# A change to a kernel

A Trainium2 kernel in Tile for eight cores. Each change is traced through the code before it is run; then its result is given, and at the end why.

## The inputs

From the reference program:

~~~python
kernel_name = 'mk_macaron_d1_jaxref_r8_d9d753'
~~~

The reference program's inputs, by name, type and shape, before any split over the cores:

~~~text
L0_attn_x: bfloat16 [32, 256, 128]
L0_attn_Wq: bfloat16 [128, 128]
L0_attn_Wk: bfloat16 [128, 128]
L0_attn_Wv: bfloat16 [128, 128]
L0_attn_Wo: bfloat16 [128, 128]
L0_attn_bo: bfloat16 [128]
L0_ffn_ln1_g: bfloat16 [128]
L0_ffn_ln1_b: bfloat16 [128]
L0_ffn_Wqkv: bfloat16 [128, 384]
L0_ffn_Wproj: bfloat16 [128, 128]
L0_ffn_ln2_g: bfloat16 [128]
L0_ffn_ln2_b: bfloat16 [128]
L0_ffn_Wgate: bfloat16 [128, 8]
L0_ffn_W1: bfloat16 [8, 128, 512]
L0_ffn_b1: bfloat16 [8, 512]
L0_ffn_W2: bfloat16 [8, 512, 128]
L0_ffn_b2: bfloat16 [8, 128]
~~~

## The kernel

This version passes the check below. Parts that the changes do not touch are left out, as marked.

~~~python
import math
import ml_dtypes
import numpy as np
import concourse.bass as bass
from concourse import mybir
from concourse.kernels.custom_comms.mesh import tile_mesh_allgather_device
dt = mybir.dt
AF = mybir.ActivationFunctionType
ALU = mybir.AluOpType
AX = mybir.AxisListType
F32, F16, BF16 = dt.float32, dt.float16, dt.bfloat16
GROUP = [list(range(8))]
EPS = 1e-5
CAPACITY = 2048.0
def input_shard_spec():
    return {}
def _f32_consts():
    p = np.arange(128)
    f = (p % 64) // 8 % 4
    inv = (1.0 / 10000.0 ** (np.arange(0, 8, 2, dtype=np.float32) / np.float32(8.0))).astype(np.float32)
    ang = np.arange(256, dtype=np.float32)[None, :] * inv[f][:, None]
    cos, sin = np.cos(ang), np.sin(ang)
    sc = np.float32(1.0 / math.sqrt(8.0))
    expw = np.tile(8.0 - np.arange(8, dtype=np.float32), (128, 1))
    return np.concatenate([cos * sc, sin * sc, cos, sin, expw], axis=1).astype(np.float32)
def _bf16_consts():
    p = np.arange(128)
    ident = np.eye(128)
    tri = (p[:, None] <= p[None, :]).astype(np.float64)
    ones = np.ones((128, 128))
    return np.concatenate([ident, tri, ones], axis=1).astype(ml_dtypes.bfloat16)
BIG = 60000.0
def _f16_consts():
    sel = np.zeros((128, 4, 2, 64))
    for hp in range(2):
        sel[48 + hp, :, hp, :] = 1.0
    r = np.arange(64)
    sel[64:, :, :] = BIG * np.eye(64)[:, None, None, :]
    tq = np.zeros((128, 64))
    tk = np.zeros((128, 64))
    tq[64:] = -BIG * (r[None, :] < r[:, None])
    tk[64:] = -BIG * (r[None, :] > r[:, None])
    return np.concatenate([sel.reshape(128, 512), tq, tk], axis=1).astype(np.float16)
# ... lines 44 to 46 left out
    def __init__(self, prio, gen, t, last):
        self.prio, self.gen, self.t, self.last, self.req = prio, gen, t, last, None
class Order:
    HOP, TABLE, BIAS = 0.2, 1.3, 0.15
    def __init__(self, tokens):
        self.free = {"pe": 0.0, "act": 0.0, "dve": 0.0, "pool": 0.0, "sp": 0.0}
        self.tokens = {k: [(0.0, f"{k}{i}") for i in range(n)] for k, n in tokens.items()}
        self.procs, self.cur, self.table = [], None, None
    def spawn(self, prio, gen):
        c = self.cur
        p = Proc(prio, gen, c.t if c else 0.0, c.last if c else None)
        self.procs.append(p)
        self.step(p, None)
    def step(self, p, value):
        keep, self.cur = self.cur, p
        try:
            p.req = p.gen.send(value)
        except StopIteration:
            self.procs.remove(p)
        self.cur = keep
    def delay(self, d):
        self.cur.t += d
    def fire(self, ev):
        ev.t = self.cur.t
    def put(self, token):
        self.tokens[token.rstrip("0123456789")].append((self.cur.t, token))
    def run(self):
        while self.procs:
            moved = True
            while moved:
                moved = False
                for p in list(self.procs):
                    if isinstance(p.req, Event) and p.req.t is not None:
                        p.t = max(p.t, p.req.t)
                        p.req = None
                        self.step(p, None)
                        moved = True
            best = None
            for p in self.procs:
                if p.req is None or isinstance(p.req, Event):
                    continue
                fastest = None
                for opt in p.req if isinstance(p.req, list) else (p.req,):
                    eng, d, tok, table = (opt + (None, None))[:4]
                    start = max(p.t + (0.0 if p.last == eng else self.HOP), self.free[eng])
                    if tok:
                        if not self.tokens[tok]:
                            continue
                        start = max(start, min(self.tokens[tok])[0] + self.HOP)
                    end = start + d + (self.BIAS if eng == "dve" else 0.0)
                    if fastest is None or end < fastest[0]:
                        fastest = (end, start, eng, d, tok, table)
                if fastest and (best is None or (fastest[1], p.prio) < best[0]):
                    best = ((fastest[1], p.prio), p) + fastest[2:]
            if best is None:
                assert not self.procs, [(p.prio, p.gen.__name__) for p in self.procs]
                return
            (start, _), p, eng, d, tok, table = best
            if table and table != self.table:
                self.table = table
                d += self.TABLE
            got = eng
            if tok:
                got = min(self.tokens[tok])
                self.tokens[tok].remove(got)
                got = got[1]
            p.t = self.free[eng] = start + d
            p.last = eng
            self.step(p, got)
def kernel(tc, ins, outs):
    nc = tc.nc
    V, S, G, T = nc.vector, nc.scalar, nc.gpsimd, nc.tensor
    out = outs[0]
    PS = bass.MemoryType.PSUM
    cf_d = nc.inline_tensor(_f32_consts(), name="cf32")
    cb_d = nc.inline_tensor(_bf16_consts(), name="cbf16")
    rk_d = nc.inline_tensor(
        np.repeat((np.arange(8)[None, :] < np.arange(8)[:, None]).astype(np.float32), 8, axis=1), name="rkmask"
    )
    ch_d = nc.inline_tensor(_f16_consts(), name="cf16")
    with (
        tc.manual_schedule(engines={mybir.EngineType.PE, mybir.EngineType.Activation, mybir.EngineType.DVE, mybir.EngineType.Pool}),
        tc.tile_pool(name="const", bufs=1) as cp,
        tc.tile_pool(name="state", bufs=1) as sp,
        tc.tile_pool(name="work", bufs=1) as wp,
        tc.tile_pool(name="small", bufs=3) as mp,
        tc.tile_pool(name="psum", bufs=1, space=PS) as psp,
    ):
        cb = cp.tile([128, 128 * 3], BF16, name="cb")
        nc.scalar.dma_start(out=cb[:], in_=cb_d[:, :])
        xin = [cp.tile([128, 4, 128], BF16, name=f"xin{j}") for j in range(2)]
        pid = nc.sync.partition_id()
        def load_x(j):
            xd = ins["L0_attn_x"][bass.ds(pid * 2 + 16 * j, 2), :, :].rearrange("b (q p) d -> p (b q) d", p=128)
            nc.sync.dma_start(out=xin[j][:], in_=xd)
        load_x(0)
        rows = cp.tile([36, 128], BF16, name="rows")
        for i, k in enumerate(["L0_ffn_ln1_g", "L0_ffn_ln1_b", "L0_ffn_ln2_g", "L0_ffn_ln2_b"]):
            nc.sync.dma_start(out=rows[32 + i : 33 + i, :], in_=ins[k][:].rearrange("(o d) -> o d", o=1))
        nc.sync.dma_start(out=rows[0:32, :], in_=ins["L0_ffn_b1"][:, :].rearrange("e (c f) -> (e c) f", f=128))
        wqkv = cp.tile([128, 384], BF16, name="wqkv")
        nc.scalar.dma_start(out=wqkv[:], in_=ins["L0_ffn_Wqkv"][:, :])
        ch = cp.tile([128, 640], F16, name="ch")
        nc.scalar.dma_start(out=ch[:], in_=ch_d[:, :])
        cf = cp.tile([128, 1024 + 8], F32, name="cf")
        nc.scalar.dma_start(out=cf[:], in_=cf_d[:, :])
        load_x(1)
        wproj = cp.tile([128, 128], BF16, name="wproj")
        nc.sync.dma_start(out=wproj[:], in_=ins["L0_ffn_Wproj"][:, :])
        wg = cp.tile([128, 8], BF16, name="wg")
        nc.sync.dma_start(out=wg[:], in_=ins["L0_ffn_Wgate"][:, :])
        bo = cp.tile([1, 128], BF16, name="bo")
        wa = cp.tile([128, 4, 128], BF16, name="wa")
        b2 = cp.tile([32, 4, 128], BF16, name="b2")
        rkm = cp.tile([128, 64], F32, name="rkm")
        w1 = cp.tile([128, 8, 512], BF16, name="w1")
        w2 = cp.tile([128, 8, 4, 128], BF16, name="w2")
        def load_rest():
            for e in range(0, 8, 2):
                yield ("sp", 1.0)
                nc.sync.dma_start(
                    out=w1[:, e : e + 2, :], in_=ins["L0_ffn_W1"][e : e + 2, :, :].rearrange("e d f -> d e f")
# ... lines 169 to 174 left out
            G.memset(b2[:], 0.0)
            yield ("sp", 3.0)
            for t in range(4):
                nc.sync.dma_start(out=b2[8 * t : 8 * t + 8, t, :], in_=ins["L0_ffn_b2"][:, :])
            nc.sync.dma_start(out=rkm[:], in_=rk_d[bass.ds(pid, 1), :].to_broadcast([128, 64]))
            yield ("sp", 2.5)
            for i, k in enumerate(["L0_attn_Wq", "L0_attn_Wk", "L0_attn_Wv", "L0_attn_Wo"]):
                nc.sync.dma_start(out=wa[:, i, :], in_=ins[k][:, :])
            nc.sync.dma_start(out=bo[:], in_=ins["L0_attn_bo"][:].rearrange("(o d) -> o d", o=1))
            O.delay(2.0)
            yield ("pool", 1.5)
            for j in range(2):
# ... lines 187 to 196 left out
        qd = [cp.tile([128, 2, 8, 256], F16, name=f"qd{j}") for j in range(3)]
        kz = [cp.tile([128, 8, 4, 2, 64], F16, name=f"kz{j}") for j in range(3)]
        kd = [cp.tile([128, 2, 8, 256], F16, name=f"kd{j}") for j in range(3)]
        qz = [cp.tile([128, 8, 4, 2, 64], F16, name=f"qz{j}") for j in range(3)]
        zsel = ch[:, 0:512].rearrange("p (o c) -> p o c", o=1).to_broadcast([128, 8, 512])
        def clear_copy(d):
            G.memset(d[:, 1, :, :].rearrange("p a t -> p (a t)").bitcast(F32), 0.0)
        def set_mask(eng, d, c0):
            m = ch[:, c0 : c0 + 64].rearrange("p (o c) -> p o c", o=1).to_broadcast([128, 32, 64])
            eng(d[:, 0, :, :].rearrange("p a (b t) -> p (a b) t", t=64), m)
        def set_select(eng, d):
            eng(d[:].rearrange("p a b h t -> p (a b h t)").rearrange("p (u c) -> p u c", c=512), zsel)
        nhalf = cp.tile([128, 8], F32, name="nhalf")
        V.memset(nhalf[:], -0.5)
        euler = cp.tile([128, 32], F32, name="euler")
        V.memset(euler[:], math.e)
        for d in (kd[0], kd[1]):
            clear_copy(d)
        id16 = cp.tile([128, 128], F16, name="id16")
        V.tensor_copy(id16[:], idb)
        id32 = cp.tile([128, 128], F32, name="id32")
        V.tensor_copy(id32[:], idb)
        scr = [nc.dram_tensor(f"scr{i}", [2, 2, 3, 8, 8, 256], F16) for i in range(12)]
        mscr = [nc.dram_tensor(f"mscr{i}", [2, 8, 4, 64], F16) for i in range(12)]
        vz = [cp.tile([128, 2, 4, 8, 18], F16, name=f"vz{j}") for j in range(2)]
        prob = [cp.tile([128, 6 * 512], F16, name=f"prob{i}") for i in range(2)]
        cols = cp.tile([128, 36], F32, name="cols")
        b1c = cols[:, 0:32].rearrange("p (e c) -> p e c", e=8)
        g1c, be1c, g2c, be2c = (cols[:, 32 + i : 33 + i] for i in range(4))
        perm = lambda a: a.rearrange("p (h i c) -> p h i c", h=2, i=8)
        wqr = cp.tile([128, 4, 128], BF16, name="wqr")
        wvf = cp.tile([128, 128], BF16, name="wvf")
        wap = cp.tile([128, 2, 128], BF16, name="wap")
        wv5 = wqkv[:].rearrange("p (c h s i) -> p s h i c", h=2, s=3, i=8)
        O = Order({"m": 2, "st": 3, "mx": 2, "po": 1, "front": 2, "ln": 2, "wv": 2})
        table = lambda n: [Event() for _ in range(n)]
        ready_m, ready_s, ready_v, ready_w = table(3), table(3), Event(), Event()
        fed, sent_hi, sent, loaded, filled, max_done, maxed, score_done = (table(12) for _ in range(8))
        valued = table(12)
        def bank(tok, shape, dtype=F32):
            return psp.tile(shape, dtype, tag=tok, name=tok)
        def prepare():
            O.delay(3.5)
            yield ("dve", 0.6)
            set_mask(V.tensor_copy, kd[0], 576)
            O.delay(2.0)
            tok = yield ("pe", 0.2, "m")
            prow = bank(tok, [128, 36], BF16)
            T.transpose(prow[:], rows[:], idb[0:36, 0:36])
            yield ("dve", 0.1)
            V.tensor_copy(cols[:], prow[:])
            prow = None
            O.put(tok)
            for j in (1, 0):
                yield ("dve", 0.9)
                r = perm(wqr[:, 2 * j + 1, :])
                for hp in range(2):
                    V.tensor_copy(perm(wqr[:, 2 * j, :])[:, hp, :, :], wv5[:, j, hp, :, :])
                    V.tensor_scalar(
# ... lines 256 to 281 left out
            set_mask(V.tensor_copy, qd[0], 512)
            yield ("act", 3.5)
            set_select(S.copy, kz[0])
            O.fire(ready_s[0])
            yield ("pool", 2.4)
            clear_copy(qd[1])
            clear_copy(kd[2])
            yield ("dve", 0.6)
            set_mask(V.tensor_copy, qd[1], 512)
            yield ("act", 3.5)
            set_select(S.copy, kz[1])
            O.fire(ready_s[1])
            yield ("pool", 4.0)
            set_mask(G.tensor_copy, kd[2], 576)
            yield ("act", 3.5)
            set_select(S.copy, qz[2])
            O.fire(ready_m[2])
            yield ("pool", 6.0)
            clear_copy(qd[2])
            set_mask(G.tensor_copy, qd[2], 512)
            for t_ in prob:
                G.memset(t_[:, 2048:3072].bitcast(F32), 0.0)
            yield ("act", 3.5)
            set_select(S.copy, kz[2])
            O.fire(ready_s[2])
        x = [sp.tile([128, 4, 128], F32, name=f"x{j}") for j in range(2)]
        xn = [sp.tile([128, 4, 128], F32, name=f"xn{j}") for j in range(2)]
        h2 = [sp.tile([128, 512], F16, name=f"h2_{j}") for j in range(2)]
        h2lo = [sp.tile([128, 512], F16, name=f"h2lo_{j}") for j in range(2)]
        saved = sp.tile([128, 8, 4, 128], F16, name="saved")
        def stats(src, double, k):
            yield ("dve", 0.4)
            st = wp.tile([128, 2, 6], F32, tag="bst" + k, name="bst")
            mv = wp.tile([128, 2, 2], F32, tag="mv" + k, name="mv")
            ve = wp.tile([128, 2, 2], F32, tag="ve" + k, name="ve")
            r = wp.tile([128, 2, 2], F32, tag="r" + k, name="r")
            for t in range(2):
                V.bn_stats(st[:, t, :], src[:, t, :])
            O.delay(0.1)
            yield ("dve", 0.15)
            for t in range(2):
                V.bn_aggr(mv[:, t, :], st[:, t, :])
            O.delay(0.1)
            yield ("dve", 0.15)
            V.tensor_scalar(out=ve[:, 0, :], in0=mv[:, :, 1], scalar1=EPS, scalar2=None, op0=ALU.add)
            if double:
                V.tensor_scalar(
                    out=ve[:, 1, :], in0=mv[:, :, 1], scalar1=1.0 + EPS, scalar2=EPS * EPS, op0=ALU.mult, op1=ALU.add
                )
            n = 2 if double else 1
            yield ("pool", 0.98 if double else 0.66)
            G.tensor_tensor(
                out=r[:, 0:n, :], in0=ve[:, 0:n, :], in1=nhalf[:, 0 : 2 * n].rearrange("p (a t) -> p a t", t=2), op=ALU.pow
            )
            return mv, r, ve[:, 1, :]
        def normalize(dst, src, mv, r, vec, k):
            yield ("dve", 0.1)
            nm = wp.tile([128, 2], F32, tag="nmr" + k, name="nmr")
            V.scalar_tensor_tensor(out=nm[:], in0=mv[:, :, 0], scalar=-1.0, in1=r, op0=ALU.mult, op1=ALU.mult)
            vec = (yield [("act", 0.78), ("dve", 0.6)]) == "dve"
            for t in range(2):
                if vec:
# ... lines 344 to 349 left out
        def turned(src, d32, gcol, bcol, vec):
            tok = yield ("pe", 0.3, "m")
            p = bank(tok, [128, 256])
            for t in range(2):
                T.transpose(p[:, 128 * t : 128 * t + 128], src[:, t, :], id32[:])
            vec = (yield [("act", 0.47), ("dve", 0.45)]) == "dve"
            if vec:
                if gcol is not None:
                    V.tensor_scalar(out=d32[:], in0=p[:], scalar1=gcol, scalar2=bcol, op0=ALU.mult, op1=ALU.add)
                else:
                    V.tensor_copy(d32[:], p[:])
            elif gcol is not None:
                S.activation(d32[:], p[:], AF.Identity, bias=bcol, scale=gcol)
            else:
                S.copy(d32[:], p[:])
            p = None
            O.put(tok)
        copy_on = {"dve": V.tensor_copy, "act": S.copy, "pool": G.tensor_copy}
        def split(hi, lo, d32, vec):
            copy_on[(yield [("dve", 0.2), ("act", 0.28)])](hi, d32[:])
            (V if (yield [("dve", 0.35), ("pool", 0.65)]) == "dve" else G).tensor_tensor(out=lo, in0=d32[:], in1=hi, op=ALU.subtract)
        SC = 1.0 / math.sqrt(8.0)
        GATHER = 8.0
        flat = lambda a: a.rearrange("p (o f) -> p o f", o=1)
        def front(A, b, vec):
# ... lines 375 to 378 left out
            src = A["src"][j][:, 2 * bb : 2 * bb + 2, :]
            k = yield ("dve", 0.0, "front")
            W = lambda shape, dtype, tag: wp.tile(shape, dtype, tag=tag + k, name=tag)
            mv, r, w_ = yield from stats(src, rope, k)
            xh = xn[j][:, 2 * bb : 2 * bb + 2, :] if rope else W([128, 2, 128], F32, "xh")
            yield from normalize(xh, src, mv, r[:, 1 if rope else 0, :], vec, k)
            if rope:
                A["scale"][b] = mp.tile([128, 2], F32, tag=f"scale{b}", name="scale")
# ... lines 387 to 391 left out
            yield from turned(xh, d32, g1c if rope else None, be1c, vec)
            h16, hlo = W([128, 256], F16, "h16"), W([128, 256], F16, "hlo")
            yield from split(h16[:], hlo[:], d32, vec)
            hl = W([128, 2, 3, 256], F16, "hl")
            sd = scr[idx]
            def send(w, a, b_):
                for hp in range(2):
                    yield ("sp", 0.5)
                    nc.sync.dma_start(
                        out=sd[w, hp, a:b_, :, :, :].rearrange("s i c t -> (i c) s t"),
                        in_=hl[64 * hp : 64 * hp + 64, w, a:b_, :],
                    )
            def lower(w, hi32, f):
                lo = hl[:, w, 1 if w else 2, :]
                if f is not None:
                    yield ("dve", 0.34)
                    V.scalar_tensor_tensor(out=lo, in0=hi32[0][:, w, :], scalar=f, in1=hl[:, w, 0, :], op0=ALU.mult, op1=ALU.subtract)
                else:
                    e_ = V if (yield [("dve", 0.35), ("pool", 0.65)]) == "dve" else G
                    e_.tensor_tensor(out=lo, in0=hi32, in1=hl[:, w, 0, :], op=ALU.subtract)
                copy_on[(yield [("dve", 0.13), ("pool", 0.35), ("act", 0.28)])](hl[:, w, 2 if w else 1, :], hl[:, w, 0, :])
# ... lines 413 to 437 left out
            else:
# ... lines 439 to 444 left out
                for w in (1, 0):
                    f = 1.0 if w else SC
                    if (yield [("dve", 0.33), ("act", 0.28)]) == "dve":
                        V.tensor_scalar(out=hl[:, w, 0, :], in0=p[:, w, :], scalar1=f, scalar2=None, op0=ALU.mult)
                    else:
# ... lines 450 to 452 left out
                def rest(tok):
                    for w in (1, 0):
                        yield from lower(w, held, 1.0 if w else SC)
                        if w == 0:
                            held.clear()
                            O.put(tok)
                        yield gate[w]
                        yield from send(w, 1, 3)
                        O.fire(gate[2 + w])
                O.spawn(O.cur.prio, rest(tok))
                for w in (1, 0):
                    yield from send(w, 0, 1)
# ... lines 465 to 468 left out
            if idx < 4:
                yield ready_v
            tok = yield ("pe", 0.15, "m")
            pv = bank(tok, [128, 2, 128])
            for t in range(2):
# ... lines 474 to 476 left out
            for hp in range(2):
                for kp in range(2):
                    copy_on[(yield [("dve", 0.2), ("act", 0.16)])](
                        vz[j][64 * hp : 64 * hp + 64, bb, kp::2, :, 9 * hp : 9 * hp + 8],
                        pv[64 * kp : 64 * kp + 64, :, :].rearrange("p k (c h i) -> p k c h i", h=2, i=8)[:, :, :, hp, :],
                    )
            pv = None
            O.put(tok)
            O.fire(valued[idx])
            for w in (1, 0):
                yield gate[2 + w]
            O.fire(sent[idx])
            O.put(k)
        def loads(idx):
            yield sent_hi[idx]
# ... lines 492 to 494 left out
            yield ready_m[n]
            O.delay(1.6)
            for hp in range(2):
                yield ("sp", 0.4)
                nc.sync.dma_start(
                    out=kd[n][8 * hp : 8 * hp + 8, :, :, :].rearrange("p c a t -> p c (a t)"),
                    in_=flat(sd[1, hp, 0, :, :, :].rearrange("i c t -> i (c t)")).to_broadcast([8, 2, 2048]),
                )
                yield ("sp", 0.55)
                nc.sync.dma_start(
                    out=qz[n][8 * hp : 8 * hp + 8, :, :, hp, :],
                    in_=sd[0, hp, 0, :, :, :].rearrange("i c (b t) -> i c b t", b=4),
                )
            O.delay(2.0)
            O.fire(loaded[idx])
        def loads_s(idx):
            yield sent[idx]
            yield loaded[idx]
            if idx >= 3:
                yield score_done[idx - 3]
            n, sd = idx % 3, scr[idx]
            yield ready_s[n]
            O.delay(1.6)
            yield ("sp", 0.4)
            nc.sync.dma_start(
                out=qd[n][0:48, :, :, :].rearrange("p c a t -> p c (a t)"),
                in_=flat(sd[0, :, :, :, :, :].rearrange("h s i c t -> (h s i) (c t)")).to_broadcast([48, 2, 2048]),
            )
            for hp in range(2):
                yield ("sp", 0.55)
                nc.sync.dma_start(
                    out=kz[n][24 * hp : 24 * hp + 24, :, :, hp, :],
                    in_=sd[1, hp, :, :, :, :].rearrange("s i c (b t) -> (s i) c b t", b=4),
                )
            O.delay(2.2)
            O.fire(filled[idx])
        def maxima():
            for idx in range(12):
                yield loaded[idx]
                raw = mp.tile([128, 2, 5, 8], F32, tag="raw", name="raw")
                box = []
                for n in range(10):
                    tok = yield ("pe", 0.27, "mx")
                    O.cur.prio = 10 * idx
                    O.spawn(10 * idx, reduce_bank(tok, idx, n, max_bank(tok, idx, n), raw, box))
                O.fire(max_done[idx])
        def max_bank(tok, idx, n):
            m_ = idx % 3
            gg, p = divmod(n, 5)
            mx = bank(tok, [128, 512])
            jobs = [(p, 3, 0), (p, 2, 256), (p, 0, 448)] if p < 4 else [(c, 1, 128 * c) for c in range(4)]
            for x_, (c, i, o) in enumerate(jobs):
                c += 4 * gg
                lw = qz[m_][:, c, i, :, :].rearrange("p h t -> p (h t)")
                if i:
                    T.matmul(
                        mx[:, o : o + 64 * i], lw, kd[m_][:, 1, c, 0 : 64 * i], start=x_ == 0, stop=False
                    )
                t0 = 64 * i
                T.matmul(
                    mx[:, o + 64 * i : o + 64 * i + 64], lw, kd[m_][:, 0, c, t0 : t0 + 64],
                    start=False, stop=x_ == len(jobs) - 1,
                )
            return mx
        def reduce_bank(tok, idx, n, mx, raw, box):
            gg, p = divmod(n, 5)
            yield ("dve", 0.6)
            V.tensor_reduce(
                out=raw[:, gg, p, :], in_=mx[:].rearrange("p (s k) -> p s k", k=64), axis=AX.X, op=ALU.max, negate=True
            )
            mx = None
            O.put(tok)
            box.append(n)
            if len(box) < 10:
                return
            O.delay(0.1)
            yield ("dve", 0.4)
            nm = mp.tile([128, 2, 4, 4], F16, tag="nm", name="nm")
            V.tensor_copy(nm[:, :, :, 0], raw[:, :, 0:4, 7])
            V.tensor_reduce(out=nm[:, :, :, 3], in_=raw[:, :, 0:4, 0:4], axis=AX.X, op=ALU.min)
            V.tensor_reduce(out=nm[:, :, :, 2], in_=raw[:, :, 0:4, 4:7], axis=AX.X, op=ALU.min)
            V.tensor_reduce(
                out=nm[:, :, :, 1], in_=raw[:, :, 4, :].rearrange("p g (c s) -> p g c s", s=2), axis=AX.X, op=ALU.min
            )
            ms = mscr[idx]
            tok = yield ("pe", 0.1, "m")
            pn = bank(tok, [32, 128], F16)
            T.transpose(pn[:], nm[:].rearrange("p g c i -> p (g c i)"), id16[:])
            e_ = yield [("act", 0.16), ("dve", 0.13)]
            nmT = wp.tile([32, 128], F16, tag=f"nmT{idx % 6}", name="nmT")
            copy_on[e_](nmT[:], pn[:])
            pn = None
            O.put(tok)
            if idx >= 3:
                yield score_done[idx - 3]
            yield ready_s[idx % 3]
            yield ("pool", 0.55)
            G.dma_start(
                out=ms[:, :, :, :].rearrange("h c i q -> (c i) h q"), in_=nmT[:].rearrange("p (h q) -> p h q", h=2)
            )
            O.delay(1.7)
            yield ("pool", 0.55)
            G.dma_start(
                out=qd[idx % 3][48:50, :, :, :].rearrange("p c a t -> p c (a t)"),
                in_=flat(ms[:, :, :, :].rearrange("h c i q -> h (c i q)")).to_broadcast([2, 2, 2048]),
            )
            O.delay(2.6)
            O.fire(maxed[idx])
        def score_bank(tok, idx, gg, p):
            m_ = idx % 3
            st = bank(tok, [128, 512])
            if p < 4:
                jobs = [(p, 0, 0, 1, 0), (p, 0, 1, 3, 64), (p, 1, 2, 2, 256), (p, 2, 2, 1, 384), (p, 2, 3, 1, 448)]
            else:
                jobs = [(c, kb, kb, 1, 128 * c + 32 * (kb - 1)) for c in range(4) for kb in (1, 3)]
            for x_, (c, kb, qb, n, o) in enumerate(jobs):
                c += 4 * gg
                t0 = 64 * qb
                T.matmul(
                    st[:, o : o + 64 * n], kz[m_][:, c, kb, :, :].rearrange("p h t -> p (h t)"),
                    qd[m_][:, 0 if kb == qb else 1, c, t0 : t0 + 64 * n], start=x_ == 0, stop=x_ == len(jobs) - 1,
                )
            return st
        def exp_bank(tok, st, p, pr, box, done):
            yield ("act", 0.48, None, "exp")
            if p < 4:
                S.activation(pr[:, 512 * p : 512 * p + 512], st[:], AF.Exp)
            else:
                zp = pr[:, 2048:3072].rearrange("p (s z q) -> p s z q", z=2, q=64)
                S.activation(zp[:, :, 1, :], st[:].rearrange("p (s q) -> p s q", q=64), AF.Exp)
            st = None
            O.put(tok)
            box.append(p)
            if len(box) == 5:
                O.fire(done)
        def pv_pair(b, gg, p, pr, po):
            j, bb = divmod(b, 2)
            c = 4 * gg + p
            o, z = 512 * p, 2048 + 256 * p
            first = c == 0
            for qt, kb, o_ in (
                (0, 0, o), (0, 1, z), (1, 0, o + 128), (1, 1, o + 256), (1, 2, o + 384), (1, 3, z + 128),
            ):
                T.matmul(
                    po[:, qt, c, :], pr[:, o_ : o_ + 128], vz[j][:, bb, kb, c, :], start=first, stop=c == 7 and kb == 3,
                )
                first = False
        used = [[Event(), Event()]]
        def scores(A):
            expd = [[Event(), Event()] for _ in range(4)]
            weighed = table(8)
            O.spawn(O.cur.prio, weigh(A, expd, weighed))
            before = A["before"]
            if before is not None:
                yield before
            for b in range(4):
# ... lines 651 to 684 left out
        def weigh_end(A, b, tok, po):
# ... lines 686 to 688 left out
            rl = wp.tile([128, 2, 16, 1], F32, tag="rl" + k, name="rl")
# ... lines 690 to 692 left out
            on = wp.tile([128, 2, 16, 8], F16, tag="on" + k, name="on")
# ... lines 694 to 701 left out
            oT = wp.tile([128, 256], F16, tag="oT" + k, name="oT")
# ... lines 703 to 717 left out
        def tl(tag, dtype=F32):
            return mp.tile([128, 4, 8], dtype, tag=tag, name=tag)
        bc = lambda a: a.rearrange("p (t o) -> p t o", o=1).to_broadcast([128, 4, 8])
        ew = expw.rearrange("p (o e) -> p o e", o=1).to_broadcast([128, 4, 8])
        def onehot(src, mxv, tag):
# ... lines 723 to 730 left out
            wm = mp.tile([128, 4], F32, tag=tag + "m", name=tag + "m")
# ... lines 732 to 738 left out
        def route(j, box, tok, mkb, ge, exp_ok):
# ... lines 740 to 746 left out
            mx1 = mp.tile([128, 4], F32, tag="mx1", name="mx1")
# ... lines 748 to 754 left out
            def power():
                if exp_ok():
                    yield ("act", 0.12)
                    S.activation(ee[:], ex[:], AF.Exp)
                else:
                    yield ("pool", 5.5)
                    G.tensor_tensor(out=ee[:], in0=euler[:].rearrange("p (t e) -> p t e", t=4), in1=ex[:], op=ALU.pow)
                O.fire(powered)
# ... lines 763 to 769 left out
            mx2 = mp.tile([128, 4], F32, tag="mx2", name="mx2")
# ... lines 771 to 774 left out
            mkb[j] = mp.tile([128, 4, 8], BF16, tag=f"mkb{j}", name="mkb")
            V.tensor_tensor(out=mkb[j][:], in0=oh1[:], in1=oh2[:], op=ALU.add)
            def gates():
                yield powered
                yield ("dve", 0.1)
                sm = mp.tile([128, 4], F32, tag="sm", name="sm")
# ... lines 781 to 783 left out
                rs_ = mp.tile([128, 4], F32, tag="rs_", name="rs_")
# ... lines 785 to 787 left out
                g_ = mp.tile([128, 4, 8], F32, tag=f"ge{j}", name="ge")
# ... lines 789 to 796 left out
        def ffn(ly, finish, src):
            A = {
# ... lines 799 to 802 left out
            turned_ = table(4)
            def emit(b, box, tok):
                j, bb = divmod(b, 2)
                xs = xn[j][:, 2 * bb : 2 * bb + 2, :]
# ... lines 807 to 813 left out
                box.clear()
                O.put(tok)
                O.spawn(O.cur.prio, after(b, j, bb, xs, cs))
            def after(b, j, bb, xs, cs):
                vec = b == 3
                k = yield ("dve", 0.0, "ln")
                mv, r, _ = yield from stats(xs, False, k)
                xh = wp.tile([128, 2, 128], F32, tag="xh" + k, name="xh")
                yield from normalize(xh, xs, mv, r[:, 0, :], vec, k)
                d32 = wp.tile([128, 256], F32, tag="d32" + k, name="d32")
                yield from turned(xh, d32, g2c, be2c, vec)
                yield from split(h2[j][:, cs], h2lo[j][:, cs], d32, vec)
                O.put(k)
                O.fire(turned_[b])
                if bb == 0:
                    return
                yield turned_[b - 1]
                tok = yield ("pe", 0.15, "m")
                pg = bank(tok, [128, 4, 8])
                for t in range(4):
                    ts_ = slice(128 * t, 128 * t + 128)
                    T.matmul(pg[:, t, :], h2[j][:, ts_], wg[:], start=t == 0, stop=False)
                for t in range(4):
                    ts_ = slice(128 * t, 128 * t + 128)
                    T.matmul(pg[:, t, :], h2lo[j][:, ts_], wg[:], start=False, stop=t == 3)
                O.spawn(O.cur.prio, settle(j))
                box, pg = [pg], None
                yield from route(j, box, tok, mkb, ge, lambda: not A["gelu"])
                O.fire(masked[j])
            A["emit"], masked = emit, table(2)
            def settle(j):
                yield masked[j]
                tok = yield ("pe", 0.1, "m")
                tot = bank(tok, [128, 8])
                for t in range(4):
                    T.matmul(tot[:], oneb, mkb[j][:, t, :], start=t == 0, stop=t == 3)
                yield ("dve", 0.1)
                mine = mp.tile([128, 8], F32, tag="mine", name="mine")
                V.tensor_copy(mine[:], tot[:])
                tot = None
                O.put(tok)
                every = mp.tile([128, 8, 8], F32, tag=f"every{j}", name="every")
                tile_mesh_allgather_device(tc, every[:], mine[:], "R p f -> S p R f", replica_groups=GROUP)
                t_gather = O.cur.t + GATHER
                tok = yield ("pe", 0.1, "m")
                pc = bank(tok, [128, 4, 8])
                T.matmul(pc[:], trib, mkb[j][:], start=True, stop=False)
                for d in range(1, 4):
                    T.matmul(pc[:, d:4, :], oneb, mkb[j][:, 0 : 4 - d, :], start=False, stop=d == 3)
                yield ("dve", 0.1)
                cn = mp.tile([128, 4, 8], F32, tag=f"cn{j}", name="cn")
                V.tensor_copy(cn[:], pc[:])
                pc = None
                O.put(tok)
                O.cur.t = max(O.cur.t, t_gather)
                yield ge["done"][j]
                if j == 0:
                    yield ("dve", 0.25)
                    A["room"] = mp.tile([128, 8], F32, tag="room", name="room")
                    V.tensor_reduce(out=A["room"][:], in_=every[:].rearrange("p r e -> p e r"), axis=AX.X, op=ALU.add)
                    V.tensor_scalar(
                        out=A["room"][:], in0=A["room"][:], scalar1=-1.0, scalar2=CAPACITY, op0=ALU.mult, op1=ALU.add
                    )
                yield ("dve", 0.14)
                wev = mp.tile([128, 8, 8], F32, tag="wev", name="wev")
                V.tensor_tensor(out=wev[:], in0=every[:], in1=rkm[:].rearrange("p (r e) -> p r e", r=8), op=ALU.mult)
                O.delay(0.12)
                yield ("dve", 0.14)
                off = mp.tile([128, 8], F32, tag="off", name="off")
                V.tensor_reduce(out=off[:], in_=wev[:].rearrange("p r e -> p e r"), axis=AX.X, op=ALU.add)
                O.delay(0.12)
                yield ("dve", 0.08)
                lim = mp.tile([128, 1, 8], F32, tag="lim", name="lim")
                if j == 0:
                    V.tensor_scalar(out=lim[:, 0, :], in0=off[:], scalar1=-1.0, scalar2=CAPACITY, op0=ALU.mult, op1=ALU.add)
                else:
                    V.tensor_tensor(out=lim[:, 0, :], in0=A["room"][:], in1=off[:], op=ALU.subtract)
                O.delay(0.12)
                yield ("dve", 0.1)
                keep = tl("keep")
                V.tensor_tensor(out=keep[:], in0=cn[:], in1=lim[:].to_broadcast([128, 4, 8]), op=ALU.is_le)
                O.delay(0.12)
                yield ("dve", 0.1)
                gk = mp.tile([128, 4, 8], F32, tag=f"gk{j}", name="gk")
                V.tensor_tensor(out=gk[:], in0=ge[j][:], in1=keep[:], op=ALU.mult)
                kept[j] = gk
                aside, A["aside"][j] = A["aside"][j], []
                def put_in():
                    for e in aside:
                        yield ("dve", 1.05)
                        combine(j, e, saved[:, e, :, :])
                    O.fire(A["emptied"][j])
                O.spawn(O.cur.prio + 1, put_in())
                tok = yield ("pe", 0.13, "m")
                pgt = bank(tok, [32, 128])
                T.transpose(pgt[:], gk[:].rearrange("p t e -> p (t e)"), id32[:])
                yield ("dve", 0.2)
                geT = mp.tile([32, 128], F16, tag=f"geT{j}", name="geT")
                V.tensor_copy(geT[:], pgt[:])
                pgt = None
                O.put(tok)
                tok = yield ("pe", 0.3, "m")
                pb2 = bank(tok, [128, 4, 128])
                T.matmul(pb2[:], geT[:], b2[:], start=True, stop=True)
                yield ("dve", 0.6)
                V.tensor_tensor(out=xn[j][:], in0=xn[j][:], in1=pb2[:], op=ALU.add)
                pb2 = None
                O.put(tok)
                one_less(j)
            def combine(j, e, y):
                for t in range(4):
                    V.scalar_tensor_tensor(
                        out=xn[j][:, t, :], in0=y[:, t, :], scalar=kept[j][:, t, e : e + 1], in1=xn[j][:, t, :],
                        op0=ALU.mult, op1=ALU.add,
                    )
                one_less(j)
            left = [9, 9]
            def one_less(j):
                left[j] -= 1
                if left[j] == 0:
                    finish(j)
            A["aside"], A["emptied"], A["gelu"] = [[], []], table(2), False
            def moe():
                units = [(j, e) for j in range(2) for e in range(8)]
                gelued, read = table(16), table(16)
                def prio(j):
                    return 40 * ly + 35 + 50 * j
                def second():
                    for i, (j, e) in enumerate(units):
                        O.cur.prio = prio(j)
                        yield gelued[i]
                        hm = prob[i % 2][:, 0:2048].rearrange("p (c t) -> p c t", c=4)
                        if j:
                            yield A["emptied"][0]
                        tok = None
                        for c in range(4):
                            if tok is None:
                                tok = yield ("pe", 0.27, "mx")
                                pe = bank(tok, [128, 4, 128])
                            else:
                                yield ("pe", 0.27)
                            for f in range(4):
                                T.matmul(
                                    pe[:, c, :], hm[:, f, 128 * c : 128 * c + 128], w2[:, e, f, :],
                                    start=c == 0 and f == 0, stop=c == 3 and f == 3,
                                )
                        O.fire(read[i])
                        O.spawn(prio(j), gather(j, e, pe, tok))
                        pe = None
                    O.fire(A["done"])
                def gather(j, e, pe, tok):
                    yield ("dve", 1.05 if j in kept else 0.6)
                    if j in kept:
                        combine(j, e, pe)
                    else:
                        V.tensor_copy(saved[:, e, :, :], pe[:])
                        A["aside"][j].append(e)
                    pe = None
                    O.put(tok)
                def gelu(tok, ph, hm, c, e, i, box):
                    yield ("act", 0.59, None, "gelu")
                    S.activation(hm[:, c, :], ph[:], AF.Gelu, bias=b1c[:, e, c : c + 1])
                    ph = None
                    O.put(tok)
                    box.append(c)
                    if len(box) == 4:
                        O.fire(gelued[i])
                yield A["scored"]
                A["gelu"] = True
                O.spawn(prio(0), second())
                for i, (j, e) in enumerate(units):
                    O.cur.prio = prio(j)
                    yield A["weighed"][6 + i] if i < 2 else read[i - 2]
                    yield turned_[2 * j]
                    yield turned_[2 * j + 1]
                    hm = prob[i % 2][:, 0:2048].rearrange("p (c t) -> p c t", c=4)
                    box = []
                    for c in range(4):
                        tok = yield ("pe", 0.27, "st")
                        ph = bank(tok, [128, 512])
                        T.matmul(ph[:], w1[:, e, 128 * c : 128 * c + 128], h2[j][:], start=True, stop=True)
                        O.spawn(prio(j), gelu(tok, ph, hm, c, e, i, box))
                        ph = None
            A["moe"] = moe
            return A
        def finish_first(j):
            V.scalar_tensor_tensor(out=x[j][:], in0=xn[j][:], scalar=0.5, in1=xin[j][:], op0=ALU.mult, op1=ALU.add)
            for bb in range(2):
                O.fire(fed[4 + 2 * j + bb])
        def emit_mid(b, box, tok):
            j, bb = divmod(b, 2)
            xs = x[j][:, 2 * bb : 2 * bb + 2, :]
            yield ("dve", 0.34)
            V.tensor_tensor(out=xs, in0=xs, in1=box[0][:], op=ALU.add)
            box.clear()
            O.put(tok)
            O.fire(fed[8 + b])
        od = out[:, :, :].rearrange("(j b) (q p) d -> p j (b q) d", j=2, p=128)
        def finish_last(j):
            xo = sp.tile([128, 512], BF16, name=f"xo{j}")
# ... lines 1014 to 1018 left out
            tile_mesh_allgather_device(tc, gat, xo[:], "R p f -> S p R f", replica_groups=GROUP)
            for n, q in enumerate((nc.sync, nc.gpsimd, nc.sync, nc.gpsimd)):
                q.dma_start(
                    out=od[:, j, 8 * n : 8 * n + 8, :],
                    in_=gat[:, 2 * n : 2 * n + 2, :].rearrange("p r (t d) -> p (r t) d", t=4),
                )
        def seq(A):
            yield from scores(A)
# ... lines 1027 to 1032 left out
        for b in range(4):
            fed[b].t = 6.5
        O.spawn(5, prepare())
        O.spawn(90, load_rest())
        for A in (A1, A2, A3):
            for b in range(4):
                idx = 4 * A["ly"] + b
                O.spawn(10 * idx + 3, front(A, b, idx < 2 or 4 <= idx < 8))
                O.spawn(10 * idx, loads(idx))
                O.spawn(10 * idx + 1, loads_s(idx))
        O.spawn(0, maxima())
        for A in (A1, A2, A3):
            O.spawn(1, seq(A))
        for A in (A1, A3):
            O.spawn(35, A["moe"]())
        O.run()
~~~

## The check

Each version is built for the chip and then run in the instruction-level simulator with its race detector on. The run must end, and the outputs must be finite and agree with the reference within bounds. A version can fail by a data race, a semaphore race, a deadlock, NaN or inf, wrong values, a read of memory that it has not written, or a refusal by the build. The simulator fills memory that was never written with NaN and refuses most reads of bytes that still belong to an earlier tile. Tile gives a tile its slot at its first write; tiles of one tag take their slots in the order in which the code first writes them, while other ready work may be reordered; a deadlock over slots is found when the kernel is built. The race detector takes semaphore waits and drains, with what follows from them, as order. Queue order serves between TensorE's matmuls and transposes, except in the row-tile case below; on another engine it does not order a compute instruction's write after an earlier compute instruction's read, whatever the distance. It also counts as data races, when nothing orders them, two engines on one PSUM bank and 32-partition quadrant, reads included; two matmuls from different row tiles of one tiling mode into one bank and quadrant; and two Pool instructions in which different Q7 cores both read or both write the same 16 partitions, the cores being counted from each operand's start partition. A wait on an engine's compute instruction covers its earlier compute instructions. Most reads of SBUF or PSUM bytes last written under another tensor's name are refused, padding included.

## Change 1, to the kernel above

~~~diff
--- before.py
+++ after.py
@@ -129,7 +129,7 @@
         tc.tile_pool(name="const", bufs=1) as cp,
         tc.tile_pool(name="state", bufs=1) as sp,
         tc.tile_pool(name="work", bufs=1) as wp,
-        tc.tile_pool(name="small", bufs=3) as mp,
+        tc.tile_pool(name="small", bufs=2) as mp,
         tc.tile_pool(name="psum", bufs=1, space=PS) as psp,
     ):
         cb = cp.tile([128, 128 * 3], BF16, name="cb")
@@ -228,7 +228,7 @@
         wvf = cp.tile([128, 128], BF16, name="wvf")
         wap = cp.tile([128, 2, 128], BF16, name="wap")
         wv5 = wqkv[:].rearrange("p (c h s i) -> p s h i c", h=2, s=3, i=8)
-        O = Order({"m": 2, "st": 3, "mx": 2, "po": 1, "front": 2, "ln": 2, "wv": 2})
+        O = Order({"m": 2, "st": 3, "mx": 2, "po": 1, "front": 2, "ln": 2, "wv": 2, "cp": 1})
         table = lambda n: [Event() for _ in range(n)]
         ready_m, ready_s, ready_v, ready_w = table(3), table(3), Event(), Event()
         fed, sent_hi, sent, loaded, filled, max_done, maxed, score_done = (table(12) for _ in range(8))
@@ -308,7 +308,7 @@
         xn = [sp.tile([128, 4, 128], F32, name=f"xn{j}") for j in range(2)]
         h2 = [sp.tile([128, 512], F16, name=f"h2_{j}") for j in range(2)]
         h2lo = [sp.tile([128, 512], F16, name=f"h2lo_{j}") for j in range(2)]
-        saved = sp.tile([128, 8, 4, 128], F16, name="saved")
+        saved = sp.tile([128, 4, 4, 128], F16, name="saved")
         def stats(src, double, k):
             yield ("dve", 0.4)
             st = wp.tile([128, 2, 6], F32, tag="bst" + k, name="bst")
@@ -528,15 +528,20 @@
                 )
             O.delay(2.2)
             O.fire(filled[idx])
+        VIA_ACT = (0, 1, 4, 5, 6, 7, 8, 9)
         def maxima():
             for idx in range(12):
                 yield loaded[idx]
                 raw = mp.tile([128, 2, 5, 8], F32, tag="raw", name="raw")
+                copied = None
+                if idx in VIA_ACT:
+                    yield ("pe", 0.0, "cp")
+                    copied = wp.tile([128, 5, 512], BF16, tag="copied", name="copied")
                 box = []
-                for n in range(10):
+                for n in (0, 5, 1, 6, 2, 7, 3, 8, 4, 9):
                     tok = yield ("pe", 0.27, "mx")
                     O.cur.prio = 10 * idx
-                    O.spawn(10 * idx, reduce_bank(tok, idx, n, max_bank(tok, idx, n), raw, box))
+                    O.spawn(10 * idx, reduce_bank(tok, idx, n, max_bank(tok, idx, n), raw, copied, box))
                 O.fire(max_done[idx])
         def max_bank(tok, idx, n):
             m_ = idx % 3
@@ -556,16 +561,36 @@
                     start=False, stop=x_ == len(jobs) - 1,
                 )
             return mx
-        def reduce_bank(tok, idx, n, mx, raw, box):
+        def reduce_bank(tok, idx, n, mx, raw, copied, box):
             gg, p = divmod(n, 5)
-            yield ("dve", 0.6)
-            V.tensor_reduce(
-                out=raw[:, gg, p, :], in_=mx[:].rearrange("p (s k) -> p s k", k=64), axis=AX.X, op=ALU.max, negate=True
-            )
+            if copied is not None and gg == 0:
+                yield ("act", 0.48)
+                S.copy(copied[:, p, :], mx[:])
+            else:
+                yield ("dve", 0.6)
+                V.tensor_reduce(
+                    out=raw[:, gg, p, :], in_=mx[:].rearrange("p (s k) -> p s k", k=64), axis=AX.X, op=ALU.max, negate=True
+                )
             mx = None
             O.put(tok)
             box.append(n)
-            if len(box) < 10:
+            if copied is not None and p == 4 and gg == 0:
+                c = copied[:].rearrange("p b (s k) -> p (b s) k", k=64)
+                for k, d in ((32, 0.75), (16, 0.4), (8, 0.25)):
+                    O.delay(0.1)
+                    yield ("dve", d)
+                    V.tensor_tensor(out=c[:, :, 0:k], in0=c[:, :, 0:k], in1=c[:, :, k : 2 * k], op=ALU.max)
+                O.delay(0.1)
+                yield ("dve", 0.4)
+                V.tensor_reduce(
+                    out=raw[:, 0, :, :].rearrange("p b s -> p (b s)"), in_=c[:, :, 0:8], axis=AX.X, op=ALU.max, negate=True
+                )
+                copied = c = None
+                O.put("cp0")
+                box.append("tree")
+                if len(box) < 11:
+                    return
+            elif len(box) < (11 if idx in VIA_ACT else 10):
                 return
             O.delay(0.1)
             yield ("dve", 0.4)
@@ -899,9 +924,9 @@
                 kept[j] = gk
                 aside, A["aside"][j] = A["aside"][j], []
                 def put_in():
-                    for e in aside:
+                    for s_, e in enumerate(aside):
                         yield ("dve", 1.05)
-                        combine(j, e, saved[:, e, :, :])
+                        combine(j, e, saved[:, s_, :, :])
                     O.fire(A["emptied"][j])
                 O.spawn(O.cur.prio + 1, put_in())
                 tok = yield ("pe", 0.13, "m")
@@ -966,7 +991,7 @@
                     if j in kept:
                         combine(j, e, pe)
                     else:
-                        V.tensor_copy(saved[:, e, :, :], pe[:])
+                        V.tensor_copy(saved[:, len(A["aside"][j]), :, :], pe[:])
                         A["aside"][j].append(e)
                     pe = None
                     O.put(tok)
~~~

### Trace

1. Hunks in order.
 - `small` pool: `bufs=3` becomes 2, so every `mp` tag loses a slot.
 - `Order` gains a token kind `"cp": 1`.
 - `saved` shrinks from `[128, 8, 4, 128]` to `[128, 4, 4, 128]` F16.
 - `maxima`: `VIA_ACT`, tile `copied` `[128, 5, 512]` BF16 (pool `wp`, one slot), bank order 0,5,1,6,2,7,3,8,4,9.
 - `reduce_bank`: banks with gg 0 go through ScalarE into `copied`, then a max tree on VectorE; the box count becomes 11 for those idx.
 - `put_in` and `gather`: `saved` is indexed by position in the aside list.

2. Space. `copied` costs 5·512·2 = 5120 bytes per partition. `saved` gives back 8192 − 4096 = 4096. One slot less per `mp` tag gives back at least `raw` 320, `every0` and `every1` 512, `wev` 256, `geT0` and `geT1` 512: already 1600. Net use falls by at least 576 bytes, so no space refusal arises.

3. Two slots in `small`: can a first write stand ahead of the release it needs? `raw` idx+2 reuses the slot of `raw` idx, whose last reads are the `nm` copies and reduces. For consecutive indices in `VIA_ACT`, `yield ("pe", 0.0, "cp")` holds the next index back until the tree of the previous one has been issued. The tightest run is idx 1, 2, 3: idx 2 takes no `cp`, and `raw` 3 needs `raw` 1. Between them lie ten reductions of idx 2 at 0.6 each on VectorE, about 6 units, while the tree and `nm` work of idx 1 is about 2.2 units at the better priority. Reads of `raw` 1 are therefore issued first.

4. Other tags of that pool. `nm` is last read by `T.transpose(pn[:], nm...)`, soon after its writes. `scale{b}` is written only for the rope layers. `cn{j}`, `every{j}`, `gk{j}`, `ge{j}`, `mkb{j}`, `geT{j}` are written once per j in each of two ffn layers: two tiles, two slots. `mine`, `wev`, `off`, `lim`, `keep` are written once per j, and their readers follow within the same settle. `route`, `onehot` and `gates` are partly left out; their printed tiles appear once per j, so the two halves of a layer occupy two slots. An unseen repeated tag cannot be judged.

5. Does a held Python name keep a slot? The process that ends `reduce_bank` keeps `raw` and `nm` while it waits on `score_done[idx - 3]`. `after` likewise does `O.put(k)` and then runs `route` while still naming `xh` and `d32`, whose one-slot tags the next holder of k may write. The slot release follows the accessors of the tile. The accessors of `raw` have all been issued before the wait, so the held name does not extend them.

6. Token `cp`. `put("cp0")` strips digits to `"cp"`, the key in `tokens`. The n=4 process returns it after issuing the last reduce. That process needs only ACT and DVE turns, neither of which depends on the next maxima index, so there is no cycle. The next `copied` is first written by an `S.copy` issued after the tree's last read of the old one; the one-slot tag is then released by accessors already ahead, and the cross-engine wait is Tile's.

7. Are all five copies issued before the tree reads? Only two `mx` tokens exist. Trip n=0: ACT copies `copied[:, 0, :]`. Trip n=2: `copied[:, 2, :]`. At n=4 the bank may be granted when n=8 frees its token while n=3 is still waiting for ACT. Both then have `p.last == "pe"`; n=3 has the earlier time, the same priority and the earlier list place, and `best` is replaced only on a strict less-than. Thus the copy of n=3 goes first, and n=4 enters the tree after its own copy. All 5·512 elements are written, under the name `copied`.

8. Box count. For n=4 the list receives 4 and later `"tree"`. If n=9 ends before the tree, its length is 10, the `elif` returns, and the tree makes 11 and continues. If the tree ends first, it sees 10 and returns, and n=9 makes 11. Exactly one process proceeds. For idx 2, 3, 10, 11 `copied` is None and the limit is 10.

9. Tree shapes. `c` is `[128, 40, 64]`. k=32 folds 64 to 32, k=16 to 16, k=8 to 8; the last reduce takes `[128, 40, 8]` to 40 values, and `raw[:, 0, :, :]` is 5·8 = 40 contiguous floats in the same b, s order as the old per-bank write. Every output coincides exactly with `in0`, and `in1` is disjoint. Both inputs start at partition 0, so the quadrant clause of the Trainium skill's page "VectorE: DVE Perf Modes" is not met. The later steps read what earlier steps wrote; Tile adds that same-engine wait. A max is no accumulation.

10. PSUM access. ScalarE reads fp32 PSUM and writes bf16 SBUF; the page "PSUM — Partial Sum Buffer" lists reads for it in any dtype. Each bank has one reader, ACT or DVE, and its token returns after the read is issued. The next matmul into that tag waits on the release. Group flags inside `max_bank` are untouched, and reordering n only permutes whole banks.

11. Does bf16 rounding spoil values? The maxima become `nm` in F16 and are written to `qd` rows 48 to 49, a shift added equally to every key of a query. The softmax divides by a sum (`rl`, partly left out), so an equal shift cancels. A maximum of 20 moves by at most about 0.06, and the exponent then exceeds 1 only slightly, with no F16 overflow. Masked entries near −3.6e9 stay finite in bf16 and lose to the unmasked diagonal. Values stand.

12. `saved` with four places. `gather` writes place `len(A["aside"][j])` and then appends; `put_in` enumerates the same list, so places and e match: aside [0, 1] uses places 0 and 1. Could j=1 overwrite places of j=0? `second` does `yield A["emptied"][0]` before any j=1 matmul, and `emptied` fires after all reads of j=0 are issued; the write-after-read wait is Tile's. Could five be set aside? For j=0, settle begins after b=1, while `moe` waits for `A["scored"]`, long after. For j=1, the eight j=0 units take about 8·4·0.59 ≈ 19 first, while `kept[1]` needs routing, up to 5.5 of pow, and `GATHER` 8. The count stays small by these estimates, but the left-out lines keep it from being exact.

13. Forecast: no fault met. The riskiest new access is the tree's read of `copied` against the next index's ACT writes into the one slot; `O.put("cp0")` after the last reduce puts those writes behind it in the code's order, and the wait is Tile's. The residual doubts are a fifth aside and an unseen `mp` tag. The version is expected to pass.

Verdict before the run: it passes the check (chance of passing: 77 in 100).

### Result

The version passed the check.

## Why change 1 passed

A near version produced NaN or inf:

~~~text
concourse.bass_interp.WorkerFailure: Worker process crashed during simulation: 1 (exit code 1), 2 (exit code 1), 3 (exit code 1), 4 (exit code 1), 5 (exit code 1), 6 (exit code 1), 7 (exit code 1), 8 (exit code 1)
Worker 1 raised bass_rust.NonfiniteError: copied_337 has 15872 nonfinite elements, 9.6875%
(The other workers' errors are in this exception's `raised`, and on stderr.)
~~~

From that version to this one:

~~~diff
--- before.py
+++ after.py
@@ -229,5 +229,5 @@
         wap = cp.tile([128, 2, 128], BF16, name="wap")
         wv5 = wqkv[:].rearrange("p (c h s i) -> p s h i c", h=2, s=3, i=8)
-        O = Order({"m": 2, "st": 3, "mx": 2, "po": 1, "front": 2, "ln": 2, "wv": 2})
+        O = Order({"m": 2, "st": 3, "mx": 2, "po": 1, "front": 2, "ln": 2, "wv": 2, "cp": 1})
         table = lambda n: [Event() for _ in range(n)]
         ready_m, ready_s, ready_v, ready_w = table(3), table(3), Event(), Event()
@@ -534,5 +534,8 @@
                 yield loaded[idx]
                 raw = mp.tile([128, 2, 5, 8], F32, tag="raw", name="raw")
-                copied = wp.tile([128, 5, 512], F16, tag="copied", name="copied") if idx in VIA_ACT else None
+                copied = None
+                if idx in VIA_ACT:
+                    yield ("pe", 0.0, "cp")
+                    copied = wp.tile([128, 5, 512], BF16, tag="copied", name="copied")
                 box = []
                 for n in (0, 5, 1, 6, 2, 7, 3, 8, 4, 9):
@@ -583,6 +586,10 @@
                     out=raw[:, 0, :, :].rearrange("p b s -> p (b s)"), in_=c[:, :, 0:8], axis=AX.X, op=ALU.max, negate=True
                 )
+                copied = c = None
+                O.put("cp0")
                 box.append("tree")
-            if len(box) < (10 if copied is None else 11):
+                if len(box) < 11:
+                    return
+            elif len(box) < (11 if idx in VIA_ACT else 10):
                 return
             O.delay(0.1)
~~~

The easiest place to break is the dtype of `copied`. `S.copy(copied[:, p, :], mx[:])` moves whole fp32 score banks, masked entries included. The masks multiply `BIG` by `-BIG`, 60000 · 60000, so a masked entry is about −3.6e9. That is far past the F16 range and well inside that of bfloat16. The rule follows from the code's constants and the formats' ranges.

In the near version `copied` was F16: "copied_337 has 15872 nonfinite elements, 9.6875%". The total is therefore 163840 = 128·40·32, the size of the 32-key half `c[:, :, 0:k]` in the first fold. In one diagonal block 496 entries of that half have key > query; two heads make 992, and 4·4 blocks of one gg make 15872 exactly. The message names no instruction; the first `V.tensor_tensor` is likely.

The old path reduced fp32 PSUM straight into F32 `raw`, so only row maxima, set by unmasked keys, reached F16 `nm`. Here BF16 keeps the masked values finite, and rounding moves only a shift common to all keys of a query. The diff also adds the `cp` token and rewrites the box test; no run of F16 with these is shown, but the count is explained by range alone.

On a chip. No chip run of this version is shown, and a pass in the simulator leaves that open.

The trace in hindsight. The forecast was right. Step 11 decided it: "Masked entries near −3.6e9 stay finite in bf16" is the exact property whose loss broke the near version. Step 13 nevertheless ranked reuse of the `copied` slot as the riskiest access; the near run stopped on range.

No step's conclusion is proved false. One phrase of step 11 is wrong: with the shift off by about 0.06 the exponent exceeds 0 slightly, and it is the exponential that exceeds 1; the absence of F16 overflow still follows. The space sum (4096 + 1600 − 5120 = 576), the tree and `nm` time of 2.2, the 40 groups and the box count of 11 recount correctly.

The pass settles the open doubts for this run: no fifth aside overran `saved`, no tag of the `small` pool deadlocked with two slots. Steps 4 and 12 rested on left-out lines, and step 12 also on Order's estimated times.

To carry over. When a change stores raw masked scores in a narrower type before the maximum is taken, check the mask's magnitude against that type's range: here 60000 · 60000 overflows F16 and fits BF16.
